# A change to a kernel

A Trainium2 kernel in raw Bass. Each change is traced through the code before it is run; then its result is given, and at the end why.

## The inputs

From the reference program:

~~~python
kernel_name = 'mk_adaln_attn_ffn_d2_seqx_r4_5e972f'
~~~

The reference program's inputs, by name, type and shape:

~~~text
x: float32 [4, 512, 256]
cond_64: float32 [4, 64]
fside_16xSxS_0: float32 [16, 512, 512]
mask_BxS_bf1: bool [4, 512]
mask_BxS_bk0: bool [4, 512]
L0_cond_wt: float32 [8, 256]
L0_cond_wg: float32 [8, 64]
L0_cond_w_gate: float32 [8, 256, 128]
L0_cond_w_up: float32 [8, 256, 128]
L0_cond_w_down: float32 [8, 128, 256]
L0_cond_sw_gate: float32 [256, 256]
L0_cond_sw_up: float32 [256, 256]
L0_cond_sw_down: float32 [256, 256]
L0_attn_Wq: float32 [64, 256]
L0_attn_Wk: float32 [64, 256]
L0_attn_Wv: float32 [64, 256]
L0_attn_Wo: float32 [256, 64]
L0_cond2_g_norm: float32 [256]
L0_cond2_Wq: float32 [256, 1024]
L0_cond2_Wkv: float32 [256, 128]
L0_cond2_q_scale: float32 [64]
L0_cond2_k_scale: float32 [64]
L0_cond2_null_attn_bias: float32 [16]
L0_cond2_w0: float32 [1, 256]
L0_cond2_b0: float32 [256]
L0_cond2_g0: float32 [256]
L0_cond2_w1: float32 [256, 256]
L0_cond2_b1: float32 [256]
L0_cond2_g1: float32 [256]
L0_cond2_w2: float32 [256, 16]
L0_cond2_b2: float32 [16]
L0_cond2_Wout: float32 [1024, 256]
L0_cond2_g_out: float32 [256]
L0_ffn_norm_scale: float32 [256]
L0_ffn_gate_w: float32 [256, 8]
L0_ffn_gate_b: float32 [8]
L0_ffn_mlp1_w: float32 [8, 256, 1024]
L0_ffn_mlp1_b: float32 [8, 1024]
L0_ffn_mlp2_w: float32 [8, 512, 256]
L0_ffn_mlp2_b: float32 [8, 256]
L1_cond_g_in: float32 [256]
L1_cond_null_attn_bias: float32 [16]
L1_cond_Wq: float32 [256, 1024]
L1_cond_Wkv: float32 [256, 128]
L1_cond_Wo: float32 [1024, 256]
L1_cond_g_out: float32 [256]
L1_attn_Wq: float32 [256, 256]
L1_attn_Wk: float32 [256, 256]
L1_attn_Wv: float32 [256, 256]
L1_attn_Wo: float32 [256, 256]
L1_cond2_g_norm: float32 [256]
L1_cond2_Wq: float32 [256, 1024]
L1_cond2_Wkv: float32 [256, 128]
L1_cond2_q_scale: float32 [64]
L1_cond2_k_scale: float32 [64]
L1_cond2_null_attn_bias: float32 [16]
L1_cond2_w0: float32 [1, 256]
L1_cond2_b0: float32 [256]
L1_cond2_g0: float32 [256]
L1_cond2_w1: float32 [256, 256]
L1_cond2_b1: float32 [256]
L1_cond2_g1: float32 [256]
L1_cond2_w2: float32 [256, 16]
L1_cond2_b2: float32 [16]
L1_cond2_Wout: float32 [1024, 256]
L1_cond2_g_out: float32 [256]
L1_ffn_clip_x: float32 [1]
L1_ffn_clip_down: float32 [1]
L1_ffn_w_gate: float32 [704, 256]
L1_ffn_w_up: float32 [704, 256]
L1_ffn_w_down: float32 [256, 704]
~~~

## The kernel

This version passes the check below. Parts that the changes do not touch are left out, as marked.

~~~python
from contextlib import ExitStack
import numpy as np
import concourse.bass as bass
from concourse import mybir
F32 = mybir.dt.float32
# ... lines 6 to 11 stand in the diff
AX = mybir.AxisListType
P = 128
B, S, D = 4, 512, 256
TB = S // P
NT = B * TB
KD = D // P
H, DH = 16, 64
DR = D // H
# ... lines 20 to 23 left out
IQ = 704
QMAX = 127.0
# ... lines 26 to 31 stand in the diff
    def __init__(self, eng, sem, base=0, per_loop=None):
        self.eng, self.sem, self.base, self.n, self.per_loop = eng, sem, base, 0, per_loop
    def after(self, ins, apart=False):
        self.n += 1
        ins.then_inc(self.sem, 1)
        self.eng.wait_ge(self.sem, self.base + self.n)
        if apart:
            self.eng.nop(nofuse=True)
    def close(self):
        assert self.per_loop is None or self.n == self.per_loop, (self.n, self.per_loop)
# ... lines 42 to 47 stand in the diff
    return ap.rearrange("(k p) -> p k", k=k)
def bias_tables(nc, sem, bank, ident, pos_reversed, layers):
    NR = NPOS // P
    with ExitStack() as ctx:
        def sb(name, shape, dt=F32):
            return ctx.enter_context(nc.sbuf_tensor(name, shape, dt))
        pos = sb("bt_pos", [P, NR])
        row = [sb(f"bt_row{l}", [P, 5, D]) for l in range(2)]
# ... lines 56 to 65 left out
        table = sb("bt_table", [H, NPOS])
# ... lines 67 to 77 left out
        block = ctx.enter_context(nc.Block())
# ... lines 79 to 181 left out
def route(nc, dv, st, logits, ex, zsum, best, best_at, lane, picked, weight, softmax_all, exp_in, exp_ready, exp_done):
    E = E0
    for t in range(NT):
        ins = nc.vector.max(best[:, t, :], logits[:, t, :])
    st.after(ins)
    for t in range(NT):
        ins = nc.vector.max_index(best_at[:, t, :], best[:, t, :], logits[:, t, :])
# ... lines 189 to 193 left out
    first = picked[:, :, 0:1].broadcast_to([P, NT, E])
# ... lines 195 to 214 left out
        def sb(name, shape, dt=F32):
            return ctx.enter_context(nc.sbuf_tensor(name, shape, dt))
# ... lines 217 to 219 left out
        wd = sb("mc_wd", [P, NE, D])
# ... lines 221 to 245 left out
        block = ctx.enter_context(nc.Block())
# ... lines 247 to 345 left out
def linear_attention(nc, sem, bank, X, Y, ident, keep_upper, wq_t, wk_t, wv_t, wo_t):
    K = 64
    with ExitStack() as ctx:
        def sb(name, shape, dt=F32):
            return ctx.enter_context(nc.sbuf_tensor(name, shape, dt))
# ... lines 351 to 374 left out
        scored = sem("la_scored")
# ... lines 376 to 383 left out
        block = ctx.enter_context(nc.Block())
        at_bank = [(5, 0), (6, 0), (7, 0), (6, 384)]
        @block.sync
        def _(sp):
            for n, w in enumerate((wq_t, wk_t)):
                sp.dma_start(wqk[:, :, n, :], w.rearrange("(k p) m -> p k m", p=P)).then_inc(weights_in, 16)
            sp.dma_start(wv[:], wv_t.rearrange("(k p) m -> p k m", p=P)).then_inc(weights_in, 16)
            sp.dma_start(wo[:], wo_t).then_inc(weights_in, 16)
            sp.dma_start(keep[:], keep_upper).then_inc(weights_in, 16)
        @block.gpsimd
        def _(gp):
            nc.gpsimd.memset(v1[:, :, K:K + 1], 1.0).then_inc(ones_set, 1)
            with gp.Fori(0, B) as b:
                gp.wait_ge(row_turned, 1 + b)
                nc.gpsimd.tensor_copy(y_row[:], Y[:, bass.ds(TB * b, TB), :]).then_inc(row_copied, 1)
# ... lines 399 to 456 left out
        def _(dv):
            dv.sem_inc(x_added, 1)
            dv.wait_ge(weights_in, 80)
            with dv.Fori(0, B) as b:
# ... lines 461 to 484 left out
                dv.wait_ge(out_done, b + 1)
                for r in range(TB):
# ... lines 487 to 494 stand in the diff
        wq = sb("wq", [P, KD, H * DH])
        wkv = sb("wkv", [P, KD, 2 * DH])
        g_norm = sb("g_norm", [P, KD])
        null_k = sb("null_k", [P, DH])
        null_w = sb("null_w", [P, KD, H])
# ... lines 500 to 509 stand in the diff
        stats = sb("stats", [P, TB, 6])
        mv = sb("mv", [P, TB, 2])
        var = sb("var", [P, TB])
        sd = sb("sd", [P, TB])
        rstd = sb("rstd", [P, TB])
# ... lines 515 to 521 stand in the diff
        params_in = sem(pre + "params_in")
        prologue = sem(pre + "prologue")
# ... lines 524 to 539 left out
        kn_ready = sem(pre + "kn_ready")
        k_turned = sem(pre + "k_turned")
# ... lines 542 to 549 stand in the diff
        AHEAD = 4
        @block.sync
        def _(sp):
            sp.dma_start(g_norm[:], columns(w["g_norm"], KD)).then_inc(params_in, 16)
            sp.dma_start(wkv[:], w["Wkv"].rearrange("(k p) n -> p k n", p=P)).then_inc(params_in, 16)
            for k in range(KD):
                sp.dma_start(wq[:, k, :], w["Wq"][P * k:P * k + P, :]).then_inc(params_in, 16)
            sp.dma_start(null_k[:], rows(w["cond"][0])).then_inc(params_in, 16)
# ... lines 558 to 568 stand in the diff
                gp.sem_inc(q_scaled, 1)
                with gp.Fori(0, B) as b:
                    gp.wait_ge(rinv_ready, b + 1)
                    for i in range(TB):
                        q = q_all[:, TB * b + i]
# ... lines 574 to 577 left out
        def _(pe):
            pe.wait_ge(params_in, 16 * (n_params + 1))
            pe.wait_ge(prologue, PRO)
            with pe.Fori(0, B) as b:
# ... lines 582 to 597 left out
                for m in range(NQ):
                    i, half = divmod(m, 2)
                    pe.wait_ge(q_copied, NQ * b + m + 1)
                    for k in range(KD):
                        ins = nc.tensor.matmul(bank[4 + m % 4][:], xnt[:, k, P * i:P * i + P],
                                               wq[:, k, 512 * half:512 * half + 512], start=k == 0, stop=k == KD - 1)
# ... lines 604 to 610 stand in the diff
        def _(ac):
            ac.sem_inc(q_copied, AHEAD)
            if cosine:
# ... lines 614 to 616 left out
            with ac.Fori(0, B) as b:
# ... lines 618 to 627 left out
                for m in range(NQ):
                    i, half = divmod(m, 2)
# ... lines 630 to 633 left out
                    nc.scalar.copy(q_all[:, TB * b + i, 8 * half:8 * half + 8, :],
                                   bank[4 + m % 4][:].rearrange("p (h d) -> p h d", d=DH)).then_inc(q_copied, 1)
                if cosine:
# ... lines 637 to 651 stand in the diff
                nc.vector.tensor_scalar(one[:, 1:2], one[:, 0:1], 1e-24, None, ALU.max).then_inc(null_ss, 1)
                dv.wait_ge(null_sd, 1)
                pro.after(nc.vector.reciprocal(one[:, 0:1], one[:, 2:3]))
                pro.after(nc.vector.tensor_scalar(null_k[:], null_k[:], one[:, 0:1], None, ALU.mult))
                pro.after(nc.vector.tensor_scalar(null_k[:], null_k[:], 8.0, None, ALU.mult))
# ... lines 657 to 669 left out
            with dv.Fori(0, B) as b:
# ... lines 671 to 686 left out
                if cosine:
                    st.after(nc.vector.tensor_tensor(k_sq[:], k_raw[:], k_raw[:], ALU.mult))
                    nc.vector.tensor_reduce(ss[:, TB * H:], k_sq[:], AX.X, ALU.add)
                    for m in range(NQ):
                        dv.wait_ge(q_copied, AHEAD + NQ * b + m + 1)
                        nc.vector.tensor_reduce(ss[:, 8 * m:8 * m + 8], squares[:, m % 2, :].rearrange("p (h d) -> p h d", d=DH),
                                                AX.X, ALU.add).then_inc(q_summed, 1)
                    dv.wait_ge(q_summed, 2 + NQ * b + NQ)
                    nc.vector.tensor_scalar(ss[:], ss[:], 1e-24, None, ALU.max).then_inc(ss_ready, 1)
                    dv.wait_ge(norm_ready, b + 1)
# ... lines 697 to 718 stand in the diff
    with ExitStack() as ctx:
        def sb(name, shape, dt=F32):
            return ctx.enter_context(nc.sbuf_tensor(pre + name, shape, dt))
# ... lines 722 to 738 stand in the diff
        scored = sem(pre + "scored")
        biased = sem(pre + "biased")
        exped = sem(pre + "exped")
        turned = sem(pre + "turned")
        pt_ready = sem(pre + "pt_ready")
        pv_done = sem(pre + "pv_done")
        o_copied = sem(pre + "o_copied")
        sums_kept = sem(pre + "sums_kept")
        block = ctx.enter_context(nc.Block())
# ... lines 748 to 752 left out
        def bias_of(j, r):
            if full:
                return bias[j][:, first_col[r]:first_col[r] + P * (r + 1)]
            return bias[j][:, P * (TB - 1 - r):S]
# ... lines 757 to 761 left out
        def _(sp):
            def load_full(t, first, last):
                for j in range(2):
                    if not first:
                        sp.wait_ge(biased, HT * t - HT + HU * (j + 1))
                    for r in range(TB):
                        sp.dma_start(bias_of(j, r), w["full"][2 * t + j, P * r:P * r + P, 0:P * (r + 1)]).then_inc(bias_in[j], 16)
            if full:
                turns(sp, load_full)
            elif not rotary:
                for h in range(H):
                    if h >= 2:
                        sp.wait_ge(biased, HU * (h - 1))
                    src = w["copies"]
                    skew = bass.AP(tensor=src.tensor, offset=src.offset + P * NPOS * h + P - 1, ap=[[NPOS - 1, P], [1, S]])
# ... lines 777 to 794 stand in the diff
                nc.gpsimd.tensor_copy(neg_max[:, h, :], max_h[j][:])
                nc.gpsimd.tensor_copy(row_sum[:, h, :], sum_h[j][:]).then_inc(sums_kept, 1)
            def head(t, first, last):
                for j in range(2):
                    if not first:
                        gp.wait_ge(biased, HT * t - HT + HU * (j + 1))
                    if not rotary:
                        nc.gpsimd.tensor_copy(null_h[j][:], null_neg[:, 2 * t + j, :]).then_inc(head_ready, 1)
# ... lines 803 to 816 left out
            if rotary:
                for j in range(2):
                    nc.gpsimd.memset(bias[j][:], 0.0).then_inc(bias_filled, 1)
                gp.wait_ge(bias_filled, 2)
                for j in range(2):
                    for d in diagonals(j):
# ... lines 823 to 831 stand in the diff
            def turn_q(t, first, blk):
                g = 2 * B * t + blk
# ... lines 834 to 883 stand in the diff
            def copy_qt(t, first, blk):
                g = 2 * B * t + blk
                ac.wait_ge(q_turned, g + 1)
# ... lines 887 to 901 stand in the diff
                ac.wait_ge(pv_done, TB * (2 * B * t + blk + 1))
                nc.scalar.copy(o_all[:, TB * b:TB * b + TB, 2 * t + j, :],
                               bank[4 + blk % 2][:, 0:TB * dh].rearrange("p (i d) -> p i d", i=TB)).then_inc(o_copied, 1)
# ... lines 905 to 916 stand in the diff
                        copy_o(t - 1, 2 * B - 1)
# ... lines 918 to 924 stand in the diff
            per_head = 1 if rotary else 1 + len(diagonals(0))
            def add_bias(t, first, u):
                j, n = divmod(u, HU)
                if n == 0:
                    if not rotary:
                        dv.wait_ge(head_ready, per_head * (2 * t + j + 1))
                    elif first:
                        dv.wait_ge(head_ready, 2)
                    if not first:
                        dv.wait_ge(sums_kept, 2 * t + j - 1)
# ... lines 935 to 944 stand in the diff
                    dv.wait_ge(pv_done, HT * t + u - 1)
                wd = P * (u % TB + 1)
# ... lines 947 to 958 stand in the diff
        def sb(name, shape, dt=F32):
            return ctx.enter_context(nc.sbuf_tensor(pre + name, shape, dt))
        wout = sb("wout", [P, H * DH // P, D])
        g_out = sb("g_out", [P, D])
        null_p = sb("null_p", [P, H, NT])
        rinv = sb("rinv", [P, H, NT])
# ... lines 965 to 976 left out
        params_in = sem(pre + "params_in")
# ... lines 978 to 983 left out
        turned = sem(pre + "turned")
# ... lines 985 to 990 left out
        block = ctx.enter_context(nc.Block())
        NC = H * DH // P
        @block.sync
        def _(sp):
            for half in range(2):
                sp.dma_start(wout[:, 4 * half:4 * half + 4, :],
                             w["Wout"].rearrange("(c p) n -> p c n", p=P)[:, 4 * half:4 * half + 4, :]).then_inc(params_in, 16)
            sp.dma_start(g_out[:], rows(w["g_out"])).then_inc(params_in, 16)
# ... lines 999 to 1046 left out
        def _(dv):
# ... lines 1048 to 1052 left out
            for half in range(2):
                dst = spread[DH * half:DH * half + DH].rearrange("p c h -> p (c h)")[:, half::H + 2]
# ... lines 1055 to 1085 left out
def null_key_attention(nc, sem, pre, bank, X, Y, ident, w):
    with ExitStack() as ctx:
        def sb(name, shape, dt=F32):
# ... lines 1089 to 1101 stand in the diff
    LIMIT, ALPHA = 7.0, 1.702
    with ExitStack() as ctx:
        def sb(name, shape, dt=F32):
            return ctx.enter_context(nc.sbuf_tensor("mf_" + name, shape, dt))
        lane = sb("lane", [P, E])
        g_norm = sb("g_norm", [P, KD])
# ... lines 1108 to 1113 left out
        params_in = sem("mf_params_in")
        w_in = [sem(f"mf_w_in{j}") for j in range(2)]
        with ExitStack() as inner:
            def tmp(name, shape, dt=F32):
                return inner.enter_context(nc.sbuf_tensor("mf_" + name, shape, dt))
# ... lines 1119 to 1140 left out
            def _(sp):
                sp.dma_start(lane[:], lane_d).then_inc(params_in, 16)
                sp.dma_start(g_norm[:], columns(norm_scale, KD)).then_inc(params_in, 16)
                sp.dma_start(gw[:], gate_w.rearrange("(k p) e -> p k e", p=P)).then_inc(params_in, 16)
                sp.dma_start(gb[:], rows(gate_b)).then_inc(params_in, 16)
                sp.dma_start(b1[:], b1_d).then_inc(params_in, 16)
                sp.dma_start(b2[:], b2_d).then_inc(params_in, 16)
            @block.gpsimd
            def _(gp):
                nc.gpsimd.tensor_tensor(X[:], X[:], Y[:], ALU.add).then_inc(x_added, 1)
            @block.vector
            def _(dv):
# ... lines 1153 to 1175 left out
                for t in range(NT):
                    dv.wait_ge(bias_done, t // 8 + 1)
                    src = bank[(t // 2) % 4 + (0 if t < 8 else 4)][:, D * (t % 2):D * (t % 2) + D]
# ... lines 1179 to 1227 left out
        low = sb("low", [P, 2, S])
# ... lines 1229 to 1234 left out
        block = ctx.enter_context(nc.Block())
# ... lines 1236 to 1238 left out
        def _(sp):
            with sp.Fori(0, E // 2) as t:
                for j in range(2):
                    sp.wait_ge(downed, CREDIT + 2 * NU * t - 2 * B * (1 - j))
                    e = 2 * t + j
                    for k in range(KD):
                        sp.dma_start(w1[j][:, k], w1_d[e, P * k:P * k + P]).then_inc(w_in[j], 16)
                    sp.dma_start(w2[j][:], w2_d[e].rearrange("(j p) n -> p j n", p=P)).then_inc(w_in[j], 16)
# ... lines 1247 to 1278 left out
        def _(ac):
            with ac.Fori(0, E // 2) as t:
                for m in range(J * NU):
                    s = J * NU * t + m
                    ac.wait_ge(glu_ready, FREE + s + 1)
                    ac.wait_ge(gated_ready, s + 1)
                    nc.scalar.activation(sig[:, m % 2, :], glu[:, m % 2, :], ACT.Sigmoid, scale=ALPHA).then_inc(sig_ready, 1)
        @block.gpsimd
        def _(gp):
            gp.sem_inc(gated_ready, FREE)
            with gp.Fori(0, E // 2) as t:
                for m in range(J * NU):
                    s = J * NU * t + m
                    gp.wait_ge(sig_ready, s + 1)
                    gp.wait_ge(hid_ready, s + 1)
                    nc.gpsimd.tensor_tensor(gated[:, m % 2, :], glu[:, m % 2, :], sig[:, m % 2, :], ALU.mult).then_inc(gated_ready, 1)
# ... lines 1295 to 1340 left out
        def sb(name, shape, dt=F32):
            return ctx.enter_context(nc.sbuf_tensor("ra_" + name, shape, dt))
        qk_all = sb("qk_all", [P, NT, 2, H, DR])
        v_all = sb("v_all", [P, NT, D])
        o_all = sb("o_all", [P, NT, H, DR])
        neg_max = sb("neg_max", [P, H, NT])
        row_sum = sb("row_sum", [P, H, NT])
# ... lines 1348 to 1365 left out
            def _(sp):
                sp.dma_start(wqk[:], wqk_t.rearrange("(k p) n -> p k n", p=P)).then_inc(weights_in, 16)
                sp.dma_start(wv[:], wv_t.rearrange("(k p) n -> p k n", p=P)).then_inc(weights_in, 16)
                sp.dma_start(wo[:], wo_t.rearrange("(k p) n -> p k n", p=P)).then_inc(weights_in, 16)
                sp.dma_start(cos[:], cos_d).then_inc(weights_in, 16)
                sp.dma_start(sin[:], sin_d).then_inc(weights_in, 16)
# ... lines 1372 to 1434 left out
        block = ctx.enter_context(nc.Block())
# ... lines 1436 to 1454 left out
        def _(ac):
            with ac.Fori(0, B) as b:
                ac.wait_ge(o_turned, 2 + b)
                ac.wait_ge(x_added, b + 1)
                for k in range(KD):
                    ins = nc.scalar.copy(ot[:, k, :], bank[k][:])
                ins.then_inc(ot_ready, 1)
# ... lines 1462 to 1477 left out
def quantised_ffn(nc, sem, bank, X, Y, ident, out, clip_x, clip_down, w_gate, w_up, w_down):
# ... lines 1479 to 1481 left out
    with ExitStack() as ctx:
        def sb(name, shape, dt=F32):
            return ctx.enter_context(nc.sbuf_tensor("qf_" + name, shape, dt))
# ... lines 1485 to 1527 left out
            def _(gp):
                nc.gpsimd.memset(wgu[:, :, NC - 1, :], 1.0).then_inc(filled, 1)
                gp.wait_ge(x_max_ready, 1)
                nc.gpsimd.partition_all_reduce(x_maxall[:], x_max[:], P, bass.bass_isa.ReduceOp.max).then_inc(x_max_all, 1)
# ... lines 1532 to 1606 left out
        with ExitStack() as inner:
# ... lines 1608 to 1623 left out
            def _(ac):
                ac.sem_inc(act_ready, FREE)
                with ac.Fori(0, B) as b:
                    for c in range(NC):
                        n = NC * b + c
                        ac.wait_ge(gated, n + 1)
                        ac.wait_ge(hid_ready, n + 1)
                        nc.scalar.activation(act[:, c % 2, :], bank[c % 2][:], ACT.Silu, scale=gu_scale[:, 0, c:c + 1]).then_inc(act_ready, 1)
            @block.vector
            def _(dv):
                dv.sem_inc(hid_ready, FREE)
                with dv.Fori(0, B) as b:
                    for c in range(NC):
# ... lines 1637 to 1640 left out
                        dst = hid[:, c, bass.ds(S * b, S)]
# ... lines 1642 to 1646 left out
        with ExitStack() as inner:
            def tmp(name, shape, dt=F32):
                return inner.enter_context(nc.sbuf_tensor("qf_" + name, shape, dt))
# ... lines 1650 to 1653 left out
            ones = tmp("ones", [P, P])
# ... lines 1655 to 1666 left out
            def _(gp):
                gp.wait_ge(hmax_ready, 1)
                nc.gpsimd.partition_all_reduce(hmaxall[:], hmax[:], P, bass.bass_isa.ReduceOp.max).then_inc(hmax_all, 1)
# ... lines 1670 to 1686 left out
            def _(dv):
# ... lines 1688 to 1709 left out
                for b in range(B):
# ... lines 1711 to 1716 left out
                    nc.vector.tensor_scalar(hq[:, b % 2], mid[:], RNE, None, ALU.subtract).then_inc(hq_ready, 1)
# ... lines 1718 to 1721 left out
            def _(sp):
                for b in range(B):
                    sp.wait_ge(res_ready, b + 1)
# ... lines 1725 to 1731 stand in the diff
            stage_semaphores.append(nc.alloc_semaphore(name=name))
            return stage_semaphores[-1]
        def stage_end():
            nc.clear_and_free_semaphores(list(stage_semaphores))
            stage_semaphores.clear()
            nc.all_engine_barrier()
        ctx.enter_context(nc.allow_non_contiguous_dma(reason="a vector's values, one to a partition"))
        bank = [ctx.enter_context(nc.psum_tensor(f"bank{i}", [P, 512], F32)) for i in range(8)]
        X = ctx.enter_context(nc.sbuf_tensor("X", [P, NT, D], F32))
        Y = ctx.enter_context(nc.sbuf_tensor("Y", [P, NT, D], F32))
        ident = ctx.enter_context(nc.sbuf_tensor("ident", [P, P], F32))
        consts_in = sem("consts_in")
        with nc.Block() as block:
            @block.sync
            def _(sp):
                sp.dma_start(ident[:], a["c_identity"]).then_inc(consts_in, 16)
                sp.dma_start(X[:], a["x"].rearrange("b (i p) d -> p (b i) d", p=P)).then_inc(consts_in, 16)
                sp.wait_ge(consts_in, 32)
        stage_end()
        tables = nc.dram_tensor("bias_tables", (2, H, NPOS), F32, kind="Internal").ap()
        copies = nc.dram_tensor("bias_copies", (2, H, P, NPOS), F32, kind="Internal").ap()
        lay = [{n: a[f"L{l}_cond2_{n}"] for n in ("w0", "b0", "g0", "w1", "b1", "g1", "w2", "b2")} for l in range(2)]
        for l in range(2):
# ... lines 1755 to 1788 stand in the diff
        a[k] = a[k].view(np.int32)
    a["c_identity"] = np.eye(P, dtype=np.float32)
    a["c_positions"] = (S - 1 - np.arange(NPOS, dtype=np.float32)).reshape(NPOS // P, P).T.copy()
    a["c_lane"] = np.tile(np.arange(E0, dtype=np.float32), (P, 1))
# ... lines 1793 to 1821 left out
~~~

## The check

Each version is built for the chip and then run in the instruction-level simulator with its race detector on. The run must end, and the outputs must be finite and agree with the reference within bounds. A version can fail by a data race, a semaphore race, a deadlock, NaN or inf, wrong values, a read of memory that it has not written, or a refusal by the build. The simulator fills memory that was never written with NaN and refuses most reads of bytes that still belong to an earlier tile. The race detector takes semaphore waits and drains, with what follows from them, as order. Queue order serves between TensorE's matmuls and transposes, except in the row-tile case below; on another engine it does not order a compute instruction's write after an earlier compute instruction's read, whatever the distance. It also counts as data races, when nothing orders them, two engines on one PSUM bank and 32-partition quadrant, reads included; two matmuls from different row tiles of one tiling mode into one bank and quadrant; and two Pool instructions in which different Q7 cores both read or both write the same 16 partitions, the cores being counted from each operand's start partition. A wait on an engine's compute instruction covers its earlier compute instructions. Most reads of SBUF or PSUM bytes last written under another tensor's name are refused, padding included.

## Change 1, to the kernel above

~~~diff
--- before.py
+++ after.py
@@ -6,6 +6,7 @@
 BF16 = mybir.dt.bfloat16
 U8 = mybir.dt.uint8
 I32 = mybir.dt.int32
+F32R = mybir.dt.float32r
 U32 = mybir.dt.uint32
 ALU = mybir.AluOpType
 ACT = mybir.ActivationFunctionType
@@ -26,6 +27,7 @@
 NPOS = S + P
 MASKED = -1.0e30
 EPS = 1e-5
+HIGH_BITS = -4096
 RNE = 12582912.0
 FREE = 2
 class Steps:
@@ -42,6 +44,8 @@
 def wait_apart(eng, sem, value):
     eng.wait_ge(sem, value)
     eng.nop(nofuse=True)
+def high_part(nc, dst, src):
+    return nc.vector.tensor_scalar(dst, src.bitcast(I32), HIGH_BITS, None, ALU.bitwise_and)
 def rows(ap, n=P):
     return ap.rearrange("(a d) -> a d", a=1).broadcast_to([n, ap.shape[0]])
 def columns(ap, k):
@@ -487,8 +491,9 @@
                     x = X[:, TB * b + r, :]
                     ins = nc.vector.tensor_tensor(x, x, bank[5 + r // 2][:, D * (r % 2):D * (r % 2) + D], ALU.add)
                 ins.then_inc(x_added, 1)
-def attention_inputs(nc, sem, pre, bank, X, ident, w, q_all, kt_all, v_all, null_neg, null_v):
+def attention_inputs(nc, sem, pre, bank, X, ident, w, q_all, kt, v_all, null_neg, null_v):
     cosine = "q_scale" in w
+    kt_high, kt_low, mask_row = kt
     with ExitStack() as ctx:
         def sb(name, shape, dt=F32):
             return ctx.enter_context(nc.sbuf_tensor(pre + name, shape, dt))
@@ -500,10 +505,12 @@
         null_b = sb("null_b", [P, H])
         null_t = sb("null_t", [P, TB, H])
         null_p = sb("null_p", [P, KD, H, DH])
-        mask_words = sb("mask_words", [P, B * S // 4], I32)
+        mask_words = sb("mask_words", [1, B * S // 4], I32)
         mask8 = mask_words[:].bitcast(U8)
         scales = sb("scales", [P, 2, DH])
-        kcol = sb("kcol", [DH, 3])
+        kt_full = sb("kt_full", [P, B, S])
+        kt_bits = sb("kt_bits", [P, B, S], I32)
+        kcol = sb("kcol", [P, 3])
         one = sb("one", [P, 3])
         xn = sb("xn", [P, TB, D])
         xnt = sb("xnt", [P, KD, S])
@@ -515,7 +522,7 @@
         squares = sb("squares", [P, 2, 512])
         k_raw = sb("k_raw", [P, TB, DH])
         k_sq = sb("k_sq", [P, TB, DH])
-        k_n = sb("k_n", [P, TB, DH])
+        k_n = sb("k_n", [P, TB, 2, DH])
         ss = sb("ss", [P, TB * (H + 1)])
         norm = sb("norm", [P, TB * (H + 1)])
         rinv = sb("rinv", [P, TB * (H + 1)])
@@ -542,8 +549,9 @@
         kt_ready = sem(pre + "kt_ready")
         null_done = sem(pre + "null_done")
         q_scaled = sem(pre + "q_scaled")
+        k_split = sem(pre + "k_split")
         block = ctx.enter_context(nc.Block())
-        n_params = 8 + 4 * cosine
+        n_params = 8 + 6 * cosine
         PRO = 11 if cosine else 5
         LOOP = 5 if cosine else 4
         NQ = 2 * TB
@@ -558,11 +566,12 @@
             for half in range(2):
                 sp.dma_start(null_v[DH * half:DH * half + DH, :], w["cond"][1].rearrange("(d a) -> d a", a=1)).then_inc(params_in, 16)
             sp.dma_start(null_b[:], rows(w["null_attn_bias"])).then_inc(params_in, 16)
-            sp.dma_start(mask_words[DH:DH + 1, :], w["mask"].rearrange("b s -> (b s)").rearrange("(a n) -> a n", a=1)).then_inc(params_in, 16)
+            sp.dma_start(mask_words[:], w["mask"].rearrange("b s -> (b s)").rearrange("(a n) -> a n", a=1)).then_inc(params_in, 16)
             if cosine:
                 for n, name in enumerate(("q_scale", "k_scale")):
                     sp.dma_start(scales[:, n, :], rows(w[name])).then_inc(params_in, 16)
-                    sp.dma_start(kcol[:, n:n + 1], w[name].rearrange("(d a) -> d a", a=1)).then_inc(params_in, 16)
+                    for half in range(2):
+                        sp.dma_start(kcol[DH * half:DH * half + DH, n:n + 1], w[name].rearrange("(d a) -> d a", a=1)).then_inc(params_in, 16)
         @block.gpsimd
         def _(gp):
             if cosine:
@@ -604,7 +613,7 @@
                     ins.then_inc(q_done, 1)
                 wait_apart(pe, kn_ready, b + 1)
                 for i in range(TB):
-                    ins = nc.tensor.transpose(bank[2][0:DH, P * i:P * i + P], k_n[:, i, :], ident[:])
+                    ins = nc.tensor.transpose(bank[2][:, P * i:P * i + P], k_n[:, i].rearrange("p s d -> p (s d)"), ident[:])
                 ins.then_inc(k_turned, 1)
                 pe.wait_ge(kt_ready, b + 1)
         @block.scalar
@@ -637,15 +646,14 @@
                     ac.wait_ge(ss_ready, b + 1)
                     nc.scalar.activation(norm[:], ss[:], ACT.Sqrt).then_inc(norm_ready, 1)
                 ac.wait_ge(k_turned, b + 1)
-                nc.scalar.activation(kt_all[0:DH, b, :], bank[2][0:DH, :], ACT.Copy, scale=kcol[:, 2:3]).then_inc(kt_ready, 1)
+                nc.scalar.activation(kt_full[:, b, :], bank[2][:], ACT.Copy, scale=kcol[:, 2:3]).then_inc(kt_ready, 1)
         @block.vector
         def _(dv):
             pro = Steps(dv, prologue)
             dv.sem_inc(null_done, 1)
             dv.sem_inc(q_summed, 2)
             dv.wait_ge(params_in, 16 * (n_params + 1))
-            mask = kt_all[DH:DH + 1, :, :].rearrange("p b s -> p (b s)")
-            pro.after(nc.vector.tensor_scalar(mask, mask8[DH:DH + 1, :], 1.0, -MASKED, ALU.subtract, ALU.mult))
+            pro.after(nc.vector.tensor_scalar(mask_row[:], mask8, 1.0, -MASKED, ALU.subtract, ALU.mult))
             if cosine:
                 pro.after(nc.vector.tensor_tensor_reduce(out=k_sq[:, 0, :], in0=null_k[:], in1=null_k[:], scale=1.0, scalar=0.0,
                                                          op0=ALU.mult, op1=ALU.add, accum_out=one[:, 0:1]))
@@ -697,22 +705,31 @@
                     dv.wait_ge(q_scaled, b + 1)
                     nc.vector.reciprocal(rinv[:], norm[:]).then_inc(rinv_ready, 1)
                     dv.wait_ge(rinv_ready, b + 1)
-                    nc.vector.tensor_tensor(k_n[:], k_raw[:], rinv[:, TB * H:].unsqueeze(2).broadcast_to([P, TB, DH]),
-                                            ALU.mult).then_inc(kn_ready, 1)
+                    for half in range(2):
+                        ins = nc.vector.tensor_tensor(k_n[:, :, half, :], k_raw[:], rinv[:, TB * H:].unsqueeze(2).broadcast_to([P, TB, DH]),
+                                                      ALU.mult)
+                    ins.then_inc(kn_ready, 1)
                     dv.wait_ge(kv_done, b + 1)
                     st.after(nc.vector.tensor_tensor(null_t[:], null, rinv[:, 0:TB * H].rearrange("p (i h) -> p i h", i=TB), ALU.mult))
                 else:
-                    nc.vector.tensor_copy(k_n[:], k_raw[:]).then_inc(kn_ready, 1)
+                    for half in range(2):
+                        ins = nc.vector.tensor_copy(k_n[:, :, half, :], k_raw[:])
+                    ins.then_inc(kn_ready, 1)
                     dv.wait_ge(kv_done, b + 1)
                     st.after(nc.vector.tensor_copy(null_t[:], null))
                 nc.vector.scalar_tensor_tensor(null_neg[:, :, bass.ds(TB * b, TB)], null_t[:].rearrange("p i h -> p h i"), -1.0,
                                                null_b[:].unsqueeze(2).broadcast_to([P, H, TB]), ALU.mult,
                                                ALU.subtract).then_inc(null_done, 1)
                 st.close()
-def attention_core(nc, sem, pre, bank, ident, w, q_src, kt_all, v_all, null_neg, neg_max, row_sum, o_all):
+            dv.wait_ge(kt_ready, B)
+            high_part(nc, kt_bits[:], kt_full[:]).then_inc(k_split, 1)
+            dv.wait_ge(k_split, 1)
+            nc.vector.tensor_copy(kt_high[:], kt_bits[:].bitcast(F32))
+            nc.vector.tensor_tensor(kt_low[:], kt_full[:], kt_bits[:].bitcast(F32), ALU.subtract)
+def attention_core(nc, sem, pre, bank, ident, w, q_src, kt, v_all, null_neg, neg_max, row_sum, o_all):
     rotary = w["bias"] == "none"
     dh = DR if rotary else DH
-    kd = dh if rotary else DH + 1
+    kd = 4 * DR if rotary else 2 * DH
     HU = B * TB
     HT = 2 * HU
     TURNS = H // 2
@@ -722,17 +739,23 @@
         full = w["bias"] == "full"
         first_col = [0, P, 3 * P, 6 * P]
         bias = [sb(f"bias{j}", [P, 10 * P if full else S]) for j in range(2)]
-        q_row = [sb(f"q_row{j}", [P, TB, 2, dh] if rotary else [P, TB, dh]) for j in range(2)]
-        qt = [sb(f"qt{j}", [kd, 2 if rotary else 1, S]) for j in range(2)]
-        logit_neg = sb("logit_neg", [P, 2, S])
-        prob = sb("prob", [P, 2, S])
+        q_row = [sb(f"q_row{j}", [P, TB, 2, 4, DR] if rotary else [P, TB, 2, DH], F32R) for j in range(2)]
+        q_bits = [sb(f"q_bits{j}", [P, TB, 2, DR] if rotary else [P, TB, DH], I32) for j in range(2)]
+        qt = [sb(f"qt{j}", [kd, 2 if rotary else 1, S], F32R) for j in range(2)]
+        ones = sb("ones", [1, P], F32R)
+        unit = sb("unit", [P, P], F32R)
+        score_bank = (bank[0], bank[1], bank[7])
+        logit_neg = sb("logit_neg", [P, 4, S])
+        prob = sb("prob", [P, 4, S])
         prob_t = sb("prob_t", [P, 2, S])
         null_h = [sb(f"null_h{j}", [P, HU]) for j in range(2)]
         max_h = [sb(f"max_h{j}", [P, HU]) for j in range(2)]
         sum_h = [sb(f"sum_h{j}", [P, HU]) for j in range(2)]
         bias_in = [sem(pre + f"bias_in{j}") for j in range(2)]
         head_ready = sem(pre + "head_ready")
+        unit_ready = sem(pre + "unit_ready")
         bias_filled = sem(pre + "bias_filled")
+        q_high = sem(pre + "q_high")
         q_staged = sem(pre + "q_staged")
         q_turned = sem(pre + "q_turned")
         qt_ready = sem(pre + "qt_ready")
@@ -777,18 +800,29 @@
                     sp.dma_start(bias[h % 2][:], skew).then_inc(bias_in[h % 2], 16)
         @block.gpsimd
         def _(gp):
+            nc.gpsimd.tensor_copy(unit[:], ident[:]).then_inc(unit_ready, 1)
             fills = len(diagonals(0))
             n_in = 16 * (TB if full else 1)
             def stage(t, first, blk):
                 j, b = divmod(blk, B)
                 if not (first and blk < 2):
                     gp.wait_ge(q_turned, 2 * B * t + blk - 1)
+                gp.wait_ge(q_high, 2 * B * t + blk + 1)
                 h = 2 * t + j
+                row = q_row[blk % 2]
                 if rotary:
                     src = q_src[:, TB * b:TB * b + TB, :, h, :]
+                    high = q_bits[blk % 2][:].bitcast(F32)
+                    for s, highs, lows in ((0, (0, 1), (2, 3)), (1, (0, 2), (1, 3))):
+                        for n in highs:
+                            nc.gpsimd.tensor_copy(row[:, :, s, n, :], high[:, :, s, :])
+                        for n in lows:
+                            ins = nc.gpsimd.tensor_tensor(row[:, :, s, n, :], src[:, :, s, :], high[:, :, s, :], ALU.subtract)
                 else:
-                    src = q_src[:, TB * b:TB * b + TB, h, :]
-                nc.gpsimd.tensor_copy(q_row[blk % 2][:], src).then_inc(q_staged, 1)
+                    high = q_bits[blk % 2][:].bitcast(F32)
+                    nc.gpsimd.tensor_copy(row[:, :, 0, :], high)
+                    ins = nc.gpsimd.tensor_tensor(row[:, :, 1, :], q_src[:, TB * b:TB * b + TB, h, :], high, ALU.subtract)
+                ins.then_inc(q_staged, 1)
             def keep_sums(t, j):
                 h = 2 * t + j
                 gp.wait_ge(exped, HT * t + HU * (j + 1))
@@ -823,9 +857,7 @@
                         nc.gpsimd.affine_select(out=d, in_=d, compare_op=ALU.is_ge, fill=MASKED, base=0,
                                                 pattern=[[-1, P]], channel_multiplier=1).then_inc(head_ready, 1)
             else:
-                for j in range(2):
-                    nc.gpsimd.memset(qt[j][DH:kd, 0, :], 1.0).then_inc(bias_filled, 1)
-                gp.wait_ge(bias_filled, 2)
+                nc.gpsimd.memset(ones[:], 1.0).then_inc(bias_filled, 2)
             turns(gp, head)
         @block.tensor
         def _(pe):
@@ -834,50 +866,65 @@
                 wait_apart(pe, q_staged, g + 1)
                 if not (first and blk == 0):
                     wait_apart(pe, qt_ready, g)
-                if rotary:
-                    for s in range(2):
-                        for i in range(TB):
-                            ins = nc.tensor.transpose(bank[6 + s][0:dh, P * i:P * i + P], q_row[blk % 2][:, i, s, :], ident[:])
-                else:
-                    for i in range(TB):
-                        ins = nc.tensor.transpose(bank[6][0:dh, P * i:P * i + P], q_row[blk % 2][:, i, :], ident[:])
+                for i in range(TB):
+                    src = q_row[blk % 2][:, i].rearrange("p s n d -> p (s n d)" if rotary else "p s d -> p (s d)")
+                    ins = nc.tensor.transpose(bank[6][:, P * i:P * i + P].bitcast(F32R), src, unit[:])
                 ins.then_inc(q_turned, 1)
             def score(t, u):
                 blk, r = divmod(u, TB)
                 b = blk % B
                 if r == 0:
                     pe.wait_ge(qt_ready, 2 * B * t + blk + 1)
-                q = qt[blk % 2]
-                keys = q[0:kd, 1, 0:P * (r + 1)] if rotary else kt_all[0:kd, b, 0:P * (r + 1)]
-                nc.tensor.matmul(bank[u % 2][:, 0:P * (r + 1)], q[0:kd, 0, P * r:P * r + P], keys,
-                                 start=True, stop=True).then_inc(scored, 1)
+                q = qt[blk % 2][:, 0, P * r:P * r + P]
+                dst = score_bank[u % 3][:, 0:P * (r + 1)]
+                if rotary:
+                    ins = nc.tensor.matmul(dst, q, qt[blk % 2][:, 1, 0:P * (r + 1)], start=True, stop=True)
+                else:
+                    kt_high, kt_low, mask_row = kt
+                    nc.tensor.matmul(dst, q, kt_high[:, b, 0:P * (r + 1)], start=True, stop=False)
+                    nc.tensor.matmul(dst, q, kt_low[:, b, 0:P * (r + 1)], start=False, stop=False)
+                    ins = nc.tensor.matmul(dst, ones[:], mask_row[:, S * b:S * b + P * (r + 1)], start=False, stop=True)
+                ins.then_inc(scored, 1)
+            def times_v(t, first, u):
+                blk, r = divmod(u, TB)
+                b, j = blk % B, blk // B
+                pe.wait_ge(pt_ready, HT * t + u + 1)
+                if r == 0 and not (first and blk < 2):
+                    pe.wait_ge(o_copied, 2 * B * t + blk - 1)
+                for c in range(r + 1):
+                    v = v_all[:, TB * b + c, bass.ds(dh * (2 * t + j), dh)] if rotary else v_all[:, TB * b + c, :]
+                    ins = nc.tensor.matmul(bank[4 + blk % 2][:, dh * r:dh * r + dh], prob_t[:, u % 2, P * c:P * c + P], v,
+                                           start=c == 0, stop=c == r)
+                ins.then_inc(pv_done, 1)
             def turn(t, first, last):
                 for u in range(HT):
                     blk, r = divmod(u, TB)
-                    b, j = blk % B, blk // B
-                    if r == 0 and not (last and blk == 2 * B - 1):
-                        nxt = blk + 1
-                        turn_q(t, first, nxt) if nxt < 2 * B else turn_q(t + 1, False, 0)
+                    if r == 2 and blk + 2 < 2 * B:
+                        turn_q(t, first, blk + 2)
+                    elif r == 2 and not last:
+                        turn_q(t + 1, False, blk + 2 - 2 * B)
                     pe.wait_ge(exped, HT * t + u + 1)
                     for c in range(r + 1):
-                        ins = nc.tensor.transpose(bank[2 + u % 2][:, P * c:P * c + P], prob[:, u % 2, P * c:P * c + P], ident[:])
+                        ins = nc.tensor.transpose(bank[2 + u % 2][:, P * c:P * c + P], prob[:, u % 4, P * c:P * c + P], ident[:])
                     ins.then_inc(turned, 1)
-                    if u + 2 < HT:
-                        score(t, u + 2)
+                    if u + 3 < HT:
+                        score(t, u + 3)
                     elif not last:
-                        score(t + 1, u + 2 - HT)
-                    pe.wait_ge(pt_ready, HT * t + u + 1)
-                    if r == 0 and not (first and blk < 2):
-                        pe.wait_ge(o_copied, 2 * B * t + blk - 1)
-                    for c in range(r + 1):
-                        v = v_all[:, TB * b + c, bass.ds(dh * (2 * t + j), dh)] if rotary else v_all[:, TB * b + c, :]
-                        ins = nc.tensor.matmul(bank[4 + blk % 2][:, dh * r:dh * r + dh], prob_t[:, u % 2, P * c:P * c + P], v,
-                                               start=c == 0, stop=c == r)
-                    ins.then_inc(pv_done, 1)
+                        if u + 3 - HT < HT % 3:
+                            pe.wait_ge(biased, HT * t + u + 2)
+                        score(t + 1, u + 3 - HT)
+                    if u:
+                        times_v(t, first, u - 1)
+                    elif not first:
+                        times_v(t - 1, False, HT - 1)
+                if last:
+                    times_v(t, False, HT - 1)
+            pe.wait_ge(unit_ready, 1)
             pe.wait_ge(bias_filled, 2)
             turn_q(0, True, 0)
-            score(0, 0)
-            score(0, 1)
+            turn_q(0, True, 1)
+            for u in range(3):
+                score(0, u)
             turns(pe, turn)
         @block.scalar
         def _(ac):
@@ -887,15 +934,15 @@
                 if not (first and blk < 2):
                     ac.wait_ge(scored, TB * (g - 1))
                 for s in range(2 if rotary else 1):
-                    ins = nc.scalar.copy(qt[blk % 2][0:dh, s, :], bank[6 + s][0:dh, :])
+                    ins = nc.scalar.copy(qt[blk % 2][:, s, :], bank[6][kd * s:kd * s + kd, :].bitcast(F32R))
                 ins.then_inc(qt_ready, 1)
             def exp(t, first, u):
                 j, n = divmod(u, HU)
                 ac.wait_ge(biased, HT * t + u + 1)
-                if not (first and u < 2):
-                    ac.wait_ge(turned, HT * t + u - 1)
+                if not (first and u < 4):
+                    ac.wait_ge(turned, HT * t + u - 3)
                 wd = P * (u % TB + 1)
-                nc.scalar.activation(prob[:, u % 2, 0:wd], logit_neg[:, u % 2, 0:wd], ACT.Exp, bias=max_h[j][:, n:n + 1],
+                nc.scalar.activation(prob[:, u % 4, 0:wd], logit_neg[:, u % 4, 0:wd], ACT.Exp, bias=max_h[j][:, n:n + 1],
                                      scale=-1.0, accum_out=sum_h[j][:, n:n + 1]).then_inc(exped, 1)
             def copy_o(t, blk):
                 j, b = divmod(blk, B)
@@ -905,12 +952,14 @@
             def turn(t, first, last):
                 for u in range(HT):
                     blk, r = divmod(u, TB)
-                    if u + 1 < HT:
-                        exp(t, first, u + 1)
+                    if u + 2 < HT:
+                        exp(t, first, u + 2)
                     elif not last:
-                        exp(t + 1, False, 0)
-                    if r == 0 and not (last and blk == 2 * B - 1):
-                        copy_qt(t, first, blk + 1) if blk + 1 < 2 * B else copy_qt(t + 1, False, 0)
+                        exp(t + 1, False, u + 2 - HT)
+                    if r == 2 and blk + 2 < 2 * B:
+                        copy_qt(t, first, blk + 2)
+                    elif r == 2 and not last:
+                        copy_qt(t + 1, False, blk + 2 - 2 * B)
                     if r == 1 and blk:
                         copy_o(t, blk - 1)
                     elif r == 1 and not first:
@@ -918,7 +967,9 @@
                 if last:
                     copy_o(t, 2 * B - 1)
             copy_qt(0, True, 0)
+            copy_qt(0, True, 1)
             exp(0, True, 0)
+            exp(0, True, 1)
             turns(ac, turn)
         @block.vector
         def _(dv):
@@ -935,10 +986,17 @@
                 wait_apart(dv, scored, HT * t + u + 1)
                 r = n % TB
                 wd = P * (r + 1)
-                nc.vector.tensor_tensor_reduce(out=logit_neg[:, u % 2, 0:wd], in0=bank[u % 2][:, 0:wd], in1=bias_of(j, r),
+                nc.vector.tensor_tensor_reduce(out=logit_neg[:, u % 4, 0:wd], in0=score_bank[u % 3][:, 0:wd], in1=bias_of(j, r),
                                                scale=-(dh ** -0.5) if rotary else -1.0,
                                                scalar=-MASKED if rotary else null_h[j][:, n:n + 1],
                                                op0=ALU.add, op1=ALU.min, accum_out=max_h[j][:, n:n + 1]).then_inc(biased, 1)
+            def split_q(t, first, blk):
+                j, b = divmod(blk, B)
+                h = 2 * t + j
+                if not (first and blk < 2):
+                    dv.wait_ge(q_staged, 2 * B * t + blk - 1)
+                src = q_src[:, TB * b:TB * b + TB, :, h, :] if rotary else q_src[:, TB * b:TB * b + TB, h, :]
+                high_part(nc, q_bits[blk % 2][:], src).then_inc(q_high, 1)
             def copy_pt(t, first, u):
                 dv.wait_ge(turned, HT * t + u + 1)
                 if not (first and u < 2):
@@ -947,12 +1005,20 @@
                 nc.vector.tensor_copy(prob_t[:, u % 2, 0:wd], bank[2 + u % 2][:, 0:wd]).then_inc(pt_ready, 1)
             def turn(t, first, last):
                 for u in range(HT):
-                    if u + 1 < HT:
-                        add_bias(t, first, u + 1)
+                    if u + 2 < HT:
+                        add_bias(t, first, u + 2)
                     elif not last:
-                        add_bias(t + 1, False, 0)
+                        add_bias(t + 1, False, u + 2 - HT)
                     copy_pt(t, first, u)
+                    ahead = u // TB + 3
+                    if u % TB == 1 and ahead < 2 * B:
+                        split_q(t, first, ahead)
+                    elif u % TB == 1 and not last:
+                        split_q(t + 1, False, ahead - 2 * B)
+            for blk in range(3):
+                split_q(0, True, blk)
             add_bias(0, True, 0)
+            add_bias(0, True, 1)
             turns(dv, turn)
 def attention_output(nc, sem, pre, bank, Y, ident, w, o_all, null_neg, null_v, neg_max, row_sum):
     with ExitStack() as ctx:
@@ -1089,13 +1155,13 @@
             return ctx.enter_context(nc.sbuf_tensor(pre + name, shape, dt))
         heads = sb("heads", [P, NT, H, DH])
         v_all = sb("v_all", [P, NT, DH])
-        kt_all = sb("kt_all", [DH + 1, B, S])
+        kt = (sb("kt_high", [P, B, S], F32R), sb("kt_low", [P, B, S], F32R), sb("mask_row", [1, B * S], F32R))
         null_neg = sb("null_neg", [P, H, NT])
         null_v = sb("null_v", [P, 1])
         neg_max = sb("neg_max", [P, H, NT])
         row_sum = sb("row_sum", [P, H, NT])
-        attention_inputs(nc, sem, pre + "i_", bank, X, ident, w, heads, kt_all, v_all, null_neg, null_v)
-        attention_core(nc, sem, pre + "c_", bank, ident, w, heads, kt_all, v_all, null_neg, neg_max, row_sum, heads)
+        attention_inputs(nc, sem, pre + "i_", bank, X, ident, w, heads, kt, v_all, null_neg, null_v)
+        attention_core(nc, sem, pre + "c_", bank, ident, w, heads, kt, v_all, null_neg, neg_max, row_sum, heads)
         attention_output(nc, sem, pre + "o_", bank, Y, ident, w, heads, null_neg, null_v, neg_max, row_sum)
 def moe_ffn(nc, sem, bank, X, Y, ident, lane_d, norm_scale, gate_w, gate_b, w1_d, b1_d, w2_d, b2_d):
     E, J = E1, I1 // P
@@ -1725,7 +1791,8 @@
                     sp.dma_start(out[b].rearrange("(i p) d -> p i d", p=P), res[:, b % 2]).then_inc(stored[b % 2], 16)
                 for j in range(2):
                     sp.wait_ge(stored[j], 16 * (B // 2))
-def program(nc, a, out):
+DEBUG_START = 0
+def program(nc, a, out, stages=99, dump=None):
     with ExitStack() as ctx:
         stage_semaphores = []
         def sem(name):
@@ -1755,34 +1822,53 @@
             lay[l]["w0"] = a[f"L{l}_cond2_w0"].rearrange("a d -> (a d)")
             lay[l]["table"] = tables[l]
             lay[l]["copies"] = copies[l]
-        bias_tables(nc, sem, bank, ident, a["c_positions"], lay)
-        stage_end()
-        moe_conditioning(nc, sem, bank, Y, a["c_x_transposed"], a["c_lane"], a["c_cond_rep"], a["c_wt_t"], a["c_wg_t"],
-                         *(a["L0_cond_" + n] for n in ("w_gate", "w_up", "w_down", "sw_gate", "sw_up", "sw_down")))
-        stage_end()
-        linear_attention(nc, sem, bank, X, Y, ident, a["c_keep_upper"], a["c_attn_wq_t"], a["c_attn_wk_t"], a["c_attn_wv_t"],
-                         a["c_attn_wo_t"])
-        stage_end()
-        def cosine(l):
-            w = {n: a[f"L{l}_cond2_{n}"] for n in ("g_norm", "Wq", "Wkv", "q_scale", "k_scale", "null_attn_bias", "Wout", "g_out")}
-            w.update(cond=a["cond_64"], mask=a["mask_BxS_bf1"], bias="table", copies=copies[l])
-            null_key_attention(nc, sem, f"ca{l}_", bank, X, Y, ident, w)
+        start = DEBUG_START
+        if start:
+            dbg = sem("dbg")
+            with nc.Block() as block:
+                @block.sync
+                def _(sp):
+                    sp.dma_start(Y[:], a["dbg_y"].rearrange("b (i p) d -> p (b i) d", p=P)).then_inc(dbg, 16)
+                    sp.wait_ge(dbg, 16)
+        if start == 0 or stages in (3, 7):
+            bias_tables(nc, sem, bank, ident, a["c_positions"], lay)
             stage_end()
-        cosine(0)
-        moe_ffn(nc, sem, bank, X, Y, ident, a["c_lane"], *(a["L0_ffn_" + n] for n in ("norm_scale", "gate_w", "gate_b")),
-                a["c_mlp1_w"], a["c_mlp1_b"], a["L0_ffn_mlp2_w"], a["L0_ffn_mlp2_b"])
-        stage_end()
-        w = {n: a["L1_cond_" + n] for n in ("Wq", "Wkv", "null_attn_bias", "g_out")}
-        w.update(g_norm=a["L1_cond_g_in"], Wout=a["L1_cond_Wo"], cond=a["cond_64"], mask=a["mask_BxS_bk0"],
-                 bias="full", full=a["fside_16xSxS_0"])
-        null_key_attention(nc, sem, "ba_", bank, X, Y, ident, w)
-        stage_end()
-        rotary_attention(nc, sem, bank, X, Y, ident, a["c_rot_wqk_t"], a["c_rot_wv_t"], a["c_rot_wo_t"], a["c_rot_cos"], a["c_rot_sin"])
-        stage_end()
-        cosine(1)
-        quantised_ffn(nc, sem, bank, X, Y, ident, out, a["L1_ffn_clip_x"], a["L1_ffn_clip_down"], a["L1_ffn_w_gate"],
-                      a["L1_ffn_w_up"], a["L1_ffn_w_down"])
-        stage_end()
+        if start <= 1 <= stages:
+            moe_conditioning(nc, sem, bank, Y, a["c_x_transposed"], a["c_lane"], a["c_cond_rep"], a["c_wt_t"], a["c_wg_t"],
+                             *(a["L0_cond_" + n] for n in ("w_gate", "w_up", "w_down", "sw_gate", "sw_up", "sw_down")))
+            stage_end()
+        if start <= 2 <= stages:
+            linear_attention(nc, sem, bank, X, Y, ident, a["c_keep_upper"], a["c_attn_wq_t"], a["c_attn_wk_t"], a["c_attn_wv_t"],
+                             a["c_attn_wo_t"])
+            stage_end()
+        def cosine(stage, l):
+            if start <= stage <= stages:
+                w = {n: a[f"L{l}_cond2_{n}"] for n in ("g_norm", "Wq", "Wkv", "q_scale", "k_scale", "null_attn_bias", "Wout", "g_out")}
+                w.update(cond=a["cond_64"], mask=a["mask_BxS_bf1"], bias="table", copies=copies[l])
+                null_key_attention(nc, sem, f"ca{l}_", bank, X, Y, ident, w)
+                stage_end()
+        cosine(3, 0)
+        if start <= 4 <= stages:
+            moe_ffn(nc, sem, bank, X, Y, ident, a["c_lane"], *(a["L0_ffn_" + n] for n in ("norm_scale", "gate_w", "gate_b")),
+                    a["c_mlp1_w"], a["c_mlp1_b"], a["L0_ffn_mlp2_w"], a["L0_ffn_mlp2_b"])
+            stage_end()
+        if start <= 5 <= stages:
+            w = {n: a["L1_cond_" + n] for n in ("Wq", "Wkv", "null_attn_bias", "g_out")}
+            w.update(g_norm=a["L1_cond_g_in"], Wout=a["L1_cond_Wo"], cond=a["cond_64"], mask=a["mask_BxS_bk0"],
+                     bias="full", full=a["fside_16xSxS_0"])
+            null_key_attention(nc, sem, "ba_", bank, X, Y, ident, w)
+            stage_end()
+        if start <= 6 <= stages:
+            rotary_attention(nc, sem, bank, X, Y, ident, a["c_rot_wqk_t"], a["c_rot_wv_t"], a["c_rot_wo_t"], a["c_rot_cos"], a["c_rot_sin"])
+            stage_end()
+        cosine(7, 1)
+        if start <= 8 <= stages:
+            quantised_ffn(nc, sem, bank, X, Y, ident, out, a["L1_ffn_clip_x"], a["L1_ffn_clip_down"], a["L1_ffn_w_gate"],
+                          a["L1_ffn_w_up"], a["L1_ffn_w_down"])
+            stage_end()
+        if dump is not None:
+            dump(nc, sem, X, Y, tables)
+_OUTS = [((B, S, D), "float32")]
 def _layout(inputs):
     a = {k: np.ascontiguousarray(v) for k, v in inputs.items()}
     for k in ("mask_BxS_bf1", "mask_BxS_bk0"):
~~~

### Trace

1. Diff hunks, in order.
- Constants: `F32R`, `HIGH_BITS`, and `high_part`, a Vector AND over an int32 view.
- `attention_inputs`: `kt_all` becomes `kt_high`, `kt_low`, `mask_row`. `mask_words` moves to partition 0, `kcol` to 128 partitions. `kt_full`, `kt_bits`, a doubled `k_n` and `k_split` are new, and `n_params` is 8+6*cosine. The key transposes now write bank[2] on all 128 partitions.
- `attention_core` buffers: `q_row`, `qt`, `ones`, `unit` in F32R. `q_bits` is new, `logit_neg` and `prob` have four slots, and scores use banks 0, 1, 7.
- Pool: `unit`, a split `stage`, `ones`, with semaphores `unit_ready`, `q_high`, `bias_filled`.
- TensorE: transposes into bank 6, three-part scores, `times_v` one unit late, lookahead 3.
- ScalarE and VectorE: lookahead 2, `split_q`.
- `null_key_attention` allocates the triple. `program` gains stage switches.

2. Parameter count. Cosine adds two `scales` loads and 2*2 `kcol` loads, six in all, matching `8 + 6 * cosine`. Both halves of `kcol` columns 0 and 1 are filled. Column 2 is computed in lines left out, so its coverage of 128 partitions is not visible. The printed read is `scale=kcol[:, 2:3]`.

3. Key path. Both halves of `k_n` are written and the second carries `kn_ready`; a wait on it covers the first. Each transpose of [128, 2*64] fills bank[2] on 128 partitions, 4*128 = 512 columns, so `bank[2][:]` is wholly written. ScalarE writes `kt_full[:, b, :]`, and PE waits `kt_ready` b+1 before reusing the bank. After the loop `dv.wait_ge(kt_ready, B)` covers four slices. `high_part(...).then_inc(k_split, 1)` and the wait order `kt_bits` before its readers. `kt_high` and `kt_low` are then written under their own names, and `mask_row` in the prologue, at partition 0 like `mask8`. The core reads them in its own later Block, beyond this Block's end.

4. Arithmetic. Is the split product complete? Non-rotary: `qt` stacks high q and low q, and the key halves are equal copies, so the first matmul gives (qh+ql)·kh and the second (qh+ql)·kl. The third adds 1*mask. Rotary: query order is h,h,l,l and key order h,l,h,l, giving hh, hl, lh, ll; 4*16 = 64 rows each. The transposed bank holds s=0 on partitions 0–63 and s=1 on 64–127, which `bank[6][kd * s:kd * s + kd, :]` selects. The low 12 bits are masked off, so the high part has 11 stored mantissa bits. The Trainium skill says raw-bit immediates reach the lane as a 32-bit pattern (DVE scalar operands page), which suits -4096. Complete.

5. PSUM accumulation. `start=True` only on the first matmul clears the bank's bits; the next two add, in PE order, over the same columns. The mask matmul has K=1 at row 0 while the others span 128 rows. That is another tiling mode, not two row tiles of one mode. The group is never interleaved with another group in that bank.

6. Score banks within a turn. Score u+3 reuses the bank of u at PE step u, after `pe.wait_ge(exped, HT * t + u + 1)`. ScalarE's exp of u waited `biased` u+1, so VectorE's read is finished. Since 32 % 3 = 2, the wrap must be tested. Unit 30 is on bank 0 and unit 31 on bank 1. At step 29, score(t+1,0) takes bank 0 and waits `biased` HT*t+31, covering unit 30. At step 30, score(t+1,1) waits HT*t+32, covering unit 31. At step 31, score(t+1,2) takes bank 7, last used by unit 29, covered by exped. The wrap closes.

7. Do those waits hang? Unit 31 is biased at VectorE step 29, before its `copy_pt(29)`. It needs score 31, issued at PE step 28, and `copy_pt(28)`, which needs PE step 28's transposes. Neither needs PE step 30. No cycle.

8. Slots of `logit_neg` and `prob`. `add_bias` has no direct wait on exp. At VectorE step u it writes slot (u+2)%4, last used by unit u-2. Preceding `copy_pt(u-1)` waited `turned` u, and PE waited `exped` u for that, so exp(u-2) is done. For `prob`, exp(u) reuses u-4, with `turned` HT*t+u-3. At t=1, u=0 that is 29, covering unit 28. HT is a multiple of 4, so slots join across turns.

9. Delayed `times_v`. Banks 2/3: transposes at step u overwrite those of u-2. PE step u-1 ran `times_v(u-2)`, which waited `pt_ready` u-1, so the copy is over. At u=0 of a later turn, unit 30 was handled at step 31; at u=1, unit 31 at step 0. `prob_t`: `copy_pt(u)` waits `pv_done` u-1, covering u-2. Output banks: `copy_o` of blk at ScalarE step 4(blk+1)+1 needs `times_v(4blk+3)`, PE step 4blk+4. The final one is issued by `if last`. Closed.

10. Query pipeline. PE prologue: turn_q(0), turn_q(1) waiting `qt_ready` 1, then three scores. ScalarE copies 0 then 1. VectorE splits 0, 1, then 2 after `q_staged` 1. Middle: blk 3 turns blk 5 at u=14, and VectorE split 5 at step 9 (9//4+3 = 5). Last: blk 6 turns (t+1,0) at u=26, split at step 21; blk 7 turns (t+1,1) at 30, split at 25. `q_row` reuse waits `q_turned` of blk-2; `q_bits` reuse waits `q_staged` of blk-2; `qt` reuse waits `scored` TB*(g-1), whose last unit is issued at PE step 4blk, before copying blk+2 at step 4blk+2. Bank 6 waits `qt_ready` g. Closed.

11. Could Pool's order hang it? The turn body of Pool is left out. Printed `keep_sums` waits are exped 16 or 32 units into the turn. Exp(15) is issued at ScalarE step 13 from score 15 at PE step 12, before PE step 14 needs stage 5. Exp(31) is issued at step 29 from score 31 at PE step 28, before step 30 needs stage (t+1,1). `head` waits on `biased` thresholds are met by VectorE steps 13 and 29, ahead of `add_bias` at 14 and 30. No cycle follows from the printed lines.

12. Operand legality. `unit` is written by Pool and waited through `unit_ready`. `ones` increments `bias_filled` by 2 at once. The Trainium skill's overview says compute semaphores go up by 1; whether the builder refuses 2 on an engine instruction is not shown, a residual risk. No Pool operand is in PSUM. Pool writes to F32R tiles produce properly typed matmul operands, and the transpose output in bank 6 is viewed as F32R like its input. Pool operands all start at partition 0, so Q7 cores keep to their own partitions.

13. Space. In inputs about 127.5 KiB persist and about 54 KiB are local, well under 208 KiB. The core's local tiles are about 42 KiB. `program` with `DEBUG_START = 0` and `stages=99` runs every stage in the old order, and `dbg_y` is not touched.

14. Weighing. No certain fault appears. The riskiest new access is the score bank at the turn wrap, closed by `pe.wait_ge(biased, HT * t + u + 2)`. Remaining doubt lies in the unseen Pool turn, the increment of 2 and the F32R build rules. The forecast is a pass.

Verdict before the run: it passes the check (chance of passing: 71 in 100).

### Result

The version was refused by the build.

~~~text
AssertionError: memset: ap has dtype dt.float32r, which MEMSET cannot write (the compiler back end fails NEFF generation with NCC_IXCG864, an ISA check); memset a float32 bitcast of the access pattern instead, ap.bitcast(dt.float32), which fills it with the constant's float32 bits (a float32r matmul truncates the low 12 mantissa bits of whatever the tile holds)
  line 1848, in cosine: null_key_attention(nc, sem, f"ca{l}_", bank, X, Y, ident, w)
  line 1164, in null_key_attention: attention_core(nc, sem, pre + "c_", bank, ident, w, heads, kt, v_all, null_neg, neg_max, row_sum, heads)
  line 801, in attention_core: @block.gpsimd
  line 860, in _: nc.gpsimd.memset(ones[:], 1.0).then_inc(bias_filled, 2)
~~~

## Trying a fix

The message says that `memset` was given an access pattern of dtype float32r, which MEMSET cannot write. The change declares `ones = sb("ones", [1, P], F32R)` and, in the non-rotary branch on Pool, fills it with `nc.gpsimd.memset(ones[:], 1.0).then_inc(bias_filled, 2)`. The old memset wrote the float32 row of `qt`, so the new line set the refusal off when the first `cosine` layer was built. A repair can write the same 1.0 bits through a float32 view and leave the tile float32r for the mask matmul. Its low 12 mantissa bits are zero, so the truncation costs nothing. Retyping `ones` would instead pair a float32 operand with the float32r `mask_row`. No other printed memset writes a float32r tile.

~~~diff
--- before.py
+++ after.py
@@ -858,5 +858,5 @@
                                                 pattern=[[-1, P]], channel_multiplier=1).then_inc(head_ready, 1)
             else:
-                nc.gpsimd.memset(ones[:], 1.0).then_inc(bias_filled, 2)
+                nc.gpsimd.memset(ones[:].bitcast(F32), 1.0).then_inc(bias_filled, 2)
             turns(gp, head)
         @block.tensor
~~~

The view names the same tile and bytes, so MEMSET gets a float32 destination and the matmul still reads float32r ones, ordered by `pe.wait_ge(bias_filled, 2)`. The patch adds no tile, wait or count. The risk is what the refusal hid: the increment by 2 on one Pool instruction, the float32r copies and transposes, and the unseen Pool turn under the deeper lookahead. The printed waits close, so a pass is more likely than not. Chance of passing: 76 in 100.

The patched version passed the check.

The pass confirms that the float32 view of `ones` ends the refusal, and that the other float32r writes and the increment of 2 pass the same check. It shows nothing of a chip, where the patched version was not run. The patch cures the fault for the check: the same tile gets 1.0, stays float32r for the mask matmul, and no order or part of the change is given up. Another place to mend would be the write itself, with a Pool copy or arithmetic instruction in place of the memset.

## Why change 1 failed

The deciding rule is one of opcode and output dtype: MEMSET may not write an access pattern typed float32r, though it may fill the same bytes through a float32 view. The rule comes from the build's message. Before the change the default `dt=F32` of `sb` protected the constant row inside `qt`; the rotary branch's `nc.gpsimd.memset(bias[j][:], 0.0)` is still protected that way.

On a chip. The build refuses this version, so no program exists and nothing reaches a chip.

The trace in hindsight. Step 12 went wrong. It said "`ones` increments `bias_filled` by 2 at once" and spent its doubt on the increment, then stated that "Pool writes to F32R tiles produce properly typed matmul operands" for Pool writes in general. It did not ask whether each opcode may write float32r. The increment was not the fault: the patched version keeps `.then_inc(bias_filled, 2)` and passes.

Step 14 named the "F32R build rules" only as leftover doubt.

Step 4's use of raw-bit immediates holds, and its count of 11 kept stored mantissa bits with 12 masked off is right for 23 bits. Step 6 names the right wait at the turn wrap, where `HT % 3` is 2. The patched version runs with those lines unchanged and passes.

To carry over. When a change retypes a tile to float32r, check every instruction that writes it by opcode and output dtype: here copy and arithmetic writes are in the passing version, while a memset of an access pattern typed float32r is refused, and one of a float32 view of the same bytes is accepted.
